# A change to a kernel

A Trainium2 kernel in raw Bass. Each change is traced through the code before it is run; then its result is given, and at the end why.

## The inputs

From the reference program:

~~~python
kernel_name = 'mk_adaln_d1_jaxref_r8_4c14a4'
~~~

The reference program's inputs, by name, type and shape:

~~~text
L0_attn_x: float32 [8, 256, 128]
L0_attn_w_down_q: float32 [64, 128]
L0_attn_w_down_kv: float32 [64, 128]
L0_attn_w_up_q: float32 [1024, 64]
L0_attn_w_up_k: float32 [1024, 64]
L0_attn_w_up_v: float32 [1024, 64]
L0_attn_w_out: float32 [128, 1024]
L0_attn_ln_scale: float32 [128]
L0_attn_ln_bias: float32 [128]
L0_ffn_gate_w: float32 [64, 128]
L0_ffn_gate_bias: float32 [64]
L0_ffn_eg_w: float32 [64, 64, 128]
L0_ffn_eu_w: float32 [64, 64, 128]
L0_ffn_ed_w: float32 [64, 128, 64]
L0_ffn_sg_w: float32 [128, 128]
L0_ffn_su_w: float32 [128, 128]
L0_ffn_sd_w: float32 [128, 128]
L0_c: float32 [8, 128]
L0_wmod: float32 [128, 768]
~~~

## The kernel

This version passes the check below. Parts that the changes do not touch are left out, as marked.

~~~python
from contextlib import ExitStack
from itertools import count
import numpy as np
import concourse.bass as bass
from concourse import mybir
F32 = mybir.dt.float32
F32R = mybir.dt.float32r
ALU = mybir.AluOpType
ACT = mybir.ActivationFunctionType
AX = mybir.AxisListType
ds = bass.ds
P = 128
B, SEQ, D = 8, 256, 128
T = B * SEQ
NT = T // P
CH = 512
NCH = T // CH
H, DH, DL = 16, 64, 64
NP = H // 2
E, INTER, K_EXP = 64, 64, 6
G, K_GRP = 8, 4
NPAIR = 1 + E // 2
WCOL = 512
WVAL = 384
LN_EPS = 1e-5
QK_SCALE = DH ** -0.5
TAKEN = -3e38
FILLER = -2e38
SWAP = [i ^ 1 for i in range(32)]
def bcast(ap, axis, n):
    return ap.unsqueeze(axis).to_broadcast([*ap.shape[:axis], n, *ap.shape[axis:]])
def wait(eng, sem, value):
    if isinstance(value, int) and value <= 0:
        return
    eng.wait_ge(sem, value)
def chunks(eng):
    yield 0
    with eng.Fori(1, NCH - 1) as c:
        yield c
    yield NCH - 1
def batches(eng):
    yield 0
    yield 1
    with eng.Fori(2, B - 1) as b:
        yield b
    yield B - 1
def steps(eng):
    for b in batches(eng):
        for j in range(NP):
            yield b * NP + j, b, j
def later(b, j, by):
    if j + by < 0:
        return None if isinstance(b, int) and b == 0 else (b - 1, j + by + NP)
    if j + by >= NP:
        return None if isinstance(b, int) and b == B - 1 else (b + 1, j + by - NP)
    return b, j + by
def behind(b, by):
    return not isinstance(b, int) or b >= by
def pairs(eng):
    yield 0, 0, 1
    yield 1, 1, 2
    with eng.Fori(1, (NPAIR - 1) // 2) as i:
        yield 2 * i, 0, i + 1
        yield 2 * i + 1, 1, i + 2
    yield NPAIR - 1, 0, None
def adaln_kernel(nc, io, out):
    ctx = ExitStack()
    with ctx:
        attn_mem, ahead_mem, moe_mem = ExitStack(), ExitStack(), ExitStack()
        def sb(name, shape, dt=F32, where=ctx):
            return where.enter_context(nc.sbuf_tensor(name, shape, dt))
        def sem(name):
            return ctx.enter_context(nc.semaphore(name))
        x_sb = sb("x_sb", [P, NT, D])
        mod = sb("mod", [P, B, 6, D])
# ... lines 76 to 78 left out
        w_raw = [sb(f"w_raw{i}", [P, WCOL]) for i in range(2)]
        w_hi = [sb(f"w_hi{i}", [P, WCOL], F32R) for i in range(2)]
# ... lines 81 to 106 left out
        with attn_mem:
            def asb(name, shape, dt=F32, where=attn_mem):
                return sb(name, shape, dt, where)
            cq = asb("cq", [P, T], F32R)
            ckv = asb("ckv", [P, T], F32R)
            ckv_tok = asb("ckv_tok", [P, NT, DL])
            w_up_hi = asb("w_up_hi", [P, 2, H * DH], F32R)
            w_up_lo = asb("w_up_lo", [P, 2, H * DH], F32R)
            w_vo = asb("w_vo", [P, NP, D])
            h0 = asb("h0", [P, NT, D])
            hT = asb("hT", [P, CH])
            hn = asb("hn", [P, 4, D])
            rope = asb("rope", [P, 2, SEQ])
            w_down = asb("w_down", [P, 2, 2 * DL])
            ln_col = asb("ln_col", [P, 2])
            with ahead_mem:
                w_up = asb("w_up", [P, 2, H * DH], where=ahead_mem)
                wv_diag = asb("wv_diag", [P, NP, P], where=ahead_mem)
                wo_t = asb("wo_t", [P, NP, D], where=ahead_mem)
                c_t = asb("c_t", [P, B], where=ahead_mem)
                c_rep = asb("c_rep", [P, B, P], where=ahead_mem)
                w_mod = asb("w_mod", [P, 6 * D], where=ahead_mem)
                gate_sign = asb("gate_sign", [P, B, D], where=ahead_mem)
                gate_size = asb("gate_size", [P, B, D], where=ahead_mem)
            scaled = [asb(f"scaled{i}", [P, CH]) for i in range(2)]
            swapped = [asb(f"swapped{i}", [P, CH]) for i in range(2)]
            qk = [asb(f"qk{i}", [P, CH]) for i in range(4)]
            row_max = [asb(f"row_max{i}", [P, 4]) for i in range(2)]
            neg_max = [asb(f"neg_max{i}", [P, 4]) for i in range(2)]
            row_sum = [asb(f"row_sum{i}", [P, 4]) for i in range(2)]
            inv_sum = [asb(f"inv_sum{i}", [P, 4]) for i in range(2)]
            probs = [asb(f"probs{i}", [P, 4, SEQ]) for i in range(2)]
            probs_t = [asb(f"probs_t{i}", [P, 2, CH]) for i in range(2)]
# ... lines 140 to 143 left out
            def msb(name, shape, dt=F32):
                return sb(name, shape, dt, moe_mem)
            silu_g = [msb(f"silu_g{i}", [P, CH]) for i in range(4)]
            h_u = [msb(f"h_u{i}", [P, CH]) for i in range(4)]
            h_e = [msb(f"h_e{i}", [P, CH]) for i in range(4)]
            h_hi = [msb(f"h_hi{i}", [P, CH], F32R) for i in range(4)]
            h_lo = [msb(f"h_lo{i}", [P, CH], F32R) for i in range(4)]
            y_t = [msb(f"y_t{i}", [P, CH]) for i in range(2)]
            y = [msb(f"y{i}", [P, 4, D]) for i in range(2)]
        ps = ctx.enter_context(nc.psum_tensor("ps", [P, 8, CH], F32))
        hT_ps, tok_ps = ps[:, 2, :], ps[:, 5, :]
        lat_ps = [ps[:, 3 + i, :] for i in range(2)]
        up_ps = [ps[:, i, :] for i in range(2)]
        s_ps = ps[:, 2:4, :].rearrange("p h (c k) -> p (h c) k", c=2)
        t_ps = [ps[:, 4 + i, :] for i in range(2)]
        o_ps = ps[:, 6, :]
        f_ps = ps[:, 7, 0:2 * D]
        side_ps = ps[:, 6, SEQ:2 * SEQ]
        acc = [ps[:, 4 + i, :] for i in range(4)]
        def ring(u, c, r):
            return ps[:, (3 * c + r) % 4, :]
        in_names = ("x", "c_t", "w_mod", "w_down", "w_up", "wv_diag", "wo_t", "ln_col", "rope",
                    "ident", "gate_w", "gate_b")
        in_x = [sem(f"in_x{c}") for c in range(NCH)]
        in_s = {n: sem("in_" + n) for n in in_names[1:]}
        in_w = [sem("in_w_even"), sem("in_w_odd")]
        (c_silu, c_spread, mod_mm, mod_copied, mod_one, w_up_split_hi, w_up_split,
         wvo_mm, wvo_ready) = map(sem, (
            "c_silu", "c_spread", "mod_mm", "mod_copied", "mod_one", "w_up_split_hi", "w_up_split",
            "wvo_mm", "wvo_ready"))
# ... lines 174 to 184 left out
        half_ready, sign_ready, size_ready, gate_ready = map(sem, (
            "half_ready", "sign_ready", "size_ready", "gate_ready"))
# ... lines 187 to 204 left out
        def _(sp):
            sp.dma_start(c_t[:, :], io["c_t"]).then_inc(in_s["c_t"], 16)
            sp.dma_start(w_mod[:, :], io["w_mod"]).then_inc(in_s["w_mod"], 16)
            xv = io["x"].rearrange("(c t p) d -> c p t d", c=NCH, p=P)
            for c in range(NCH):
                sp.dma_start(x_sb[:, 4 * c:4 * c + 4, :], xv[c]).then_inc(in_x[c], 16)
            for name, tile in (("ident", ident), ("ln_col", ln_col), ("w_down", w_down), ("w_up", w_up),
                               ("rope", rope), ("wv_diag", wv_diag), ("wo_t", wo_t),
                               ("gate_w", gate_w)):
                t = tile[(slice(None),) * len(tile.shape)]
                sp.dma_start(t, io[name]).then_inc(in_s[name], 16)
            sp.dma_start(gate_b[:, :], io["gate_b"].to_broadcast([P, E])).then_inc(in_s["gate_b"], 16)
            for p, par, _ in pairs(sp):
                wait(sp, w_split, p - 1)
                sp.dma_start(w_raw[par][:, :], io["w_pairs"][ds(p, 1)].rearrange("o p n -> (o p) n")
                             ).then_inc(in_w[par], 16)
            ov = out.rearrange("(c t p) d -> c p t d", c=NCH, p=P)
            for c in range(NCH):
# ... lines 223 to 226 left out
        def _(pe):
            pe.wait_ge(c_spread, 1)
            pe.wait_ge(in_s["w_mod"], 16)
            for b in range(B):
                mm = pe.matmul(ps[:, b // 2, (b % 2) * 2 * D:(b % 2 + 1) * 2 * D], c_rep[:, b, :],
                               w_mod[:, 0:2 * D], start=True, stop=True)
                if b % 2:
                    mm.then_inc(mod_mm, 1)
            def other_rows(batches):
                for b in batches:
                    if b >= 4:
                        pe.wait_ge(mod_copied, b + 1)
                    pe.matmul(ps[:, 4 + b % 4, :], c_rep[:, b, :], w_mod[:, 2 * D:6 * D], start=True,
                              stop=True).then_inc(mod_mm, 1)
            other_rows(range(4))
            pe.wait_ge(in_s["ident"], 16)
            pe.wait_ge(in_s["w_down"], 16)
            pe.wait_ge(mod_copied, B // 2)
            def project(n, b, j):
                wait(pe, swap_ready, n - 1)
                for half, lat in ((0, cq), (1, ckv)):
                    for w in (w_up_hi, w_up_lo):
                        mm = pe.matmul(up_ps[j % 2][:, half * SEQ:(half + 1) * SEQ],
                                       w[:, half, j * P:(j + 1) * P], lat[:, ds(b * SEQ, SEQ)],
                                       start=(w is w_up_hi), stop=(w is w_up_lo))
                mm.then_inc(up_mm, 1)
            for c in chunks(pe):
                if isinstance(c, int) and c == NCH - 1:
                    pe.wait_ge(cq_ready, 1)
                    pe.wait_ge(ckv_ready, 1)
                    pe.wait_ge(w_up_split, 4)
                    for n in range(3):
                        project(n, 0, n)
                pe.wait_ge(hn_ready, 4 * c + 4)
                for k in range(4):
                    mm = pe.transpose(hT_ps[:, k * P:(k + 1) * P], hn[:, k, :], ident[:, :])
                mm.then_inc(hT_mm, 1)
                if isinstance(c, int) and c == 0:
                    other_rows(range(4, B))
                pe.wait_ge(hT_ready, c + 1)
                if isinstance(c, int) and c == 0:
                    pe.wait_ge(mod_copied, B // 2 + 6)
                wait(pe, cq_ready, c)
                wait(pe, ckv_ready, c)
                wait(pe, ckvt_ready, c)
                pe.matmul(lat_ps[0], w_down[:, 0, :], hT[:, :], start=True, stop=True)
                pe.matmul(lat_ps[1], w_down[:, 1, :], hT[:, :], start=True, stop=True)
                for k in range(4):
                    mm = pe.matmul(tok_ps[:, k * DL:(k + 1) * DL], hT[:, k * P:(k + 1) * P],
                                   w_down[:, 1, 0:DL], start=True, stop=True)
                mm.then_inc(lat_mm, 1)
                if isinstance(c, int) and c == 0:
                    pe.wait_ge(in_s["wv_diag"], 16)
                    pe.wait_ge(in_s["wo_t"], 16)
                    pe.wait_ge(mod_copied, B // 2 + B)
                    for j in range(NP):
                        mm = pe.matmul(ps[:, 6 + j // 4, (j % 4) * D:(j % 4 + 1) * D],
                                       wv_diag[:, j, :], wo_t[:, j, :], start=True, stop=True)
                    mm.then_inc(wvo_mm, 1)
            pe.wait_ge(cq_ready, NCH)
            pe.wait_ge(ckv_ready, NCH)
            pe.wait_ge(ckvt_ready, NCH)
            pe.wait_ge(wvo_ready, 1)
            def score(n, b, j):
                pe.wait_ge(qk_ready, n + 1)
                for h in range(2):
                    wait(pe, exp_done, 4 * n - 2 + 2 * h)
                    r = slice(DH * h, DH * (h + 1))
                    for qh in range(2):
                        mm = pe.matmul(s_ps[:, 2 * h + qh, :], qk[j % 4][r, qh * P:(qh + 1) * P],
                                       qk[j % 4][r, SEQ:2 * SEQ], start=True, stop=True)
                    mm.then_inc(s_mm, 1)
            def turn(n, b, j):
                for h in range(2):
                    pe.wait_ge((probs0_ready, probs1_ready)[h], 2 * n + 2 if h == 0 else n + 1)
                    wait(pe, (t0_copied, t1_copied)[h], n)
                    for kh in range(2):
                        for qh in range(2):
                            at = kh * SEQ + qh * P
                            mm = pe.transpose(t_ps[h][:, at:at + P],
                                              probs[j % 2][:, 2 * h + qh, kh * P:(kh + 1) * P], ident[:, :])
                    mm.then_inc(t_mm, 1)
            def mix(n, b, j):
                pe.wait_ge(t0_copied, n + 1)
                pe.wait_ge(t1_copied, n + 1)
                pe.wait_ge(kv_ready, b + 1)
                wait(pe, mix_ready, n)
                for kh in range(2):
                    for h in range(2):
                        mm = pe.matmul(o_ps[DL * h:DL * (h + 1), 0:SEQ], kv_now[:, kh, :],
                                       probs_t[j % 2][:, h, kh * SEQ:(kh + 1) * SEQ],
                                       start=(kh == 0), stop=(kh == 1))
                mm.then_inc(pv_mm, 1)
            def finish(n, b, j):
                pe.wait_ge(mix_ready, n + 1)
                if j == 0:
                    wait(pe, fin_copied, b)
                for qh in range(2):
                    mm = pe.matmul(f_ps[:, qh * D:(qh + 1) * D], mix_t[j % 2][:, qh * P:(qh + 1) * P],
                                   w_vo[:, j, :], start=(j == 0 and qh == 0), stop=(j == NP - 1),
                                   skip_group_check=True)
                mm.then_inc(fin_mm, 1)
            def h2_turn(b):
                pe.wait_ge(h2_ready, b + 1)
                for k in range(2):
                    mm = pe.transpose(side_ps[:, k * P:(k + 1) * P], h2_now[:, k, :], ident[:, :])
                mm.then_inc(h2t_mm, 1)
            def route(b):
                pe.wait_ge(h2t_ready, b + 1)
                for k in range(2):
                    mm = pe.matmul(side_ps[:, k * E:(k + 1) * E], h2t_now[:, k * P:(k + 1) * P],
                                   gate_w[:, :], start=True, stop=True)
                mm.then_inc(logit_mm, 1)
            def comb_turn(b, to):
                pe.wait_ge(comb2_ready, b + 1)
                for k in range(2):
                    mm = pe.transpose(to[:, k * P:(k + 1) * P], comb_2[:, k, :], ident[:, :])
                mm.then_inc(combt_mm, 1)
            score(0, 0, 0)
            pe.wait_ge(in_s["gate_w"], 16)
            for n, b, j in steps(pe):
                side = None
# ... lines 349 to 369 left out
            route(B - 2)
            def product(bank, w, par, cols, c, first=True, last=True):
                for a, x, k in ((w_hi, h2_hi, 0), (w_hi, h2_lo, 1), (w_lo, h2_hi, 2)):
                    mm = pe.matmul(bank, a[par][:, cols], x[:, c * CH:(c + 1) * CH],
                                   start=(k == 0), stop=(k == 2))
                return mm
            def down(u, c, par, first, last):
                pe.wait_ge(hlo_ready, u + 1)
                wcols = slice(256, 384)
                for a, x, k in ((w_hi, h_hi, 0), (w_hi, h_lo, 1), (w_lo, h_hi, 2)):
                    mm = pe.matmul(acc[c], a[par][:, wcols], x[c][:, :], start=(first and k == 0),
                                   stop=(last and k == 2), skip_group_check=True)
                mm.then_inc(down_mm, 1)
            pe.wait_ge(ones_ready, 2)
            for p, par, _ in pairs(pe):
                shared = isinstance(p, int) and p == 0
                pe.wait_ge(w_split, p + 1)
                for c in range(NCH):
                    u = p * NCH + c
                    wait(pe, he_ready, u - 1)
                    if shared:
                        pe.wait_ge(h2lo_ready, 2 * c + 2)
                    product(ring(u, c, 0), None, par, slice(0, 128), c).then_inc(gate_mm, 1)
                    if shared and c == 2:
                        pe.wait_ge(exp_ready, B - 1)
# ... lines 395 to 397 left out
                    wait(pe, silu_ready, u)
                    product(ring(u, c, 1), None, par, slice(128, 256), c).then_inc(upx_mm, 1)
                    wait(pe, hu_ready, u)
                    if isinstance(p, int) and p == 1:
                        pe.wait_ge(combs_ready, 2 * c + 2)
                    right = ones[:, :] if shared else comb_s[:, c * CH:(c + 1) * CH]
                    pe.matmul(ring(u, c, 2), w_hi[par][:, 384:512], right, start=True,
                              stop=True).then_inc(sel_mm, 1)
                    if shared and c < 2:
                        continue
# ... lines 408 to 415 left out
                    if shared and c == 2:
                        pe.wait_ge(t1_copied, B * NP)
                    down(u - 2, (c - 2) % 4, par if c >= 2 else 1 - par,
                         isinstance(p, int) and u - 2 < NCH, False)
            U = NPAIR * NCH
# ... lines 421 to 429 left out
        def _(dve):
            word = count()
            def wait_by_memset(sem, value):
                dve.wait_ge(sem, value)
                at = next(word) % P
                dve.memset(unused[:, at:at + 1], 0.0)
            def layernorm_stats(src, k0, st, ag, rs, done, tiles=4):
                for k in range(tiles):
                    dve.bn_stats(stats[:, k0 + k, :], src(k)).then_inc(st, 1)
                wait_by_memset(st, tiles * done + tiles)
                for k in range(tiles):
                    dve.bn_aggr(mv[:, k0 + k, :], stats[:, k0 + k, :]).then_inc(ag, 1)
                dve.wait_ge(ag, tiles * done + tiles)
                dve.tensor_scalar(var_eps[:, k0:k0 + tiles], mv[:, k0:k0 + tiles, 1], LN_EPS, None,
                                  ALU.add).then_inc(rs[0], 1)
            def normalise(dst, src, k0, rs, done, ready, tiles=4):
                dve.wait_ge(rs[1], done + 1)
                for k in range(tiles):
                    dve.tensor_scalar(dst(k), src(k), mv[:, k0 + k, 0:1], rstd[:, k0 + k:k0 + k + 1],
                                      ALU.subtract, ALU.mult).then_inc(ready, 1)
            dve.wait_ge(c_silu, 1)
            dve.tensor_copy(c_rep[:, :, :], c_t[:, :].unsqueeze(2).to_broadcast([P, B, P])
                            ).then_inc(c_spread, 1)
            def one_more(batches, row, copied):
                dve.wait_ge(mod_copied, copied)
                dve.tensor_scalar(mod[:, batches, row, :], mod[:, batches, row, :], 1.0, None, ALU.add
                                  ).then_inc(mod_one, 1)
            def latent_low(c):
                for bank, lat, hi, ready in ((0, cq, cq_hi, cq_ready), (1, ckv, ckv_hi, ckv_ready)):
                    dve.wait_ge(hi, c + 1)
                    dve.tensor_tensor(lat[DL:P, ds(c * CH, CH)], lat_ps[bank][DL:P, :],
                                      lat[DL:P, ds(c * CH, CH)], ALU.subtract).then_inc(ready, 1)
            def x_tile(c, k):
                return x_sb[:, ds(c * 4 + k, 1), :]
            def h0_tile(c, k):
                return h0[:, ds(c * 4 + k, 1), :]
            def stats_a(c):
                layernorm_stats(lambda k: x_tile(c, k), 0, st_a, ag_a, rs_a, c)
            def rotate(n, b, j):
                dve.wait_ge(up_mm, n + 1)
                wait(dve, qk_ready, n - 1)
                dve.tensor_tensor(scaled[j % 2][:, :].rearrange("p (a t) -> p a t", a=2),
                                  up_ps[j % 2].rearrange("p (a t) -> p a t", a=2),
                                  bcast(rope[:, 0, :], 1, 2), ALU.mult).then_inc(scaled_ready, 1)
                dve.stream_shuffle(swapped[j % 2][:, :], up_ps[j % 2], SWAP).then_inc(swap_ready, 1)
            dve.wait_ge(in_x[0], 16)
            stats_a(0)
            for c in chunks(dve):
                if isinstance(c, int) and c == NCH - 1:
                    dve.wait_ge(in_s["rope"], 16)
                    for n in range(3):
                        rotate(n, 0, n)
                normalise(lambda k: h0_tile(c, k), lambda k: x_tile(c, k), 0, rs_a, c, nm_a)
                if isinstance(c, int) and c == 0:
                    one_more(slice(0, 2), 1, 1)
                    dve.wait_ge(mod_one, 1)
                dve.wait_ge(nm_a, 4 * c + 4)
                h0c = h0[:, ds(c * 4, 4), :].rearrange("p (b t) d -> p b t d", t=2)
                dve.tensor_tensor(h0c, h0c, bcast(mod[:, ds(c * 2, 2), 1, :], 2, 2), ALU.mult
                                  ).then_inc(ml_a, 1)
                dve.wait_ge(ml_a, c + 1)
                dve.tensor_tensor(h0c, h0c, bcast(mod[:, ds(c * 2, 2), 0, :], 2, 2), ALU.add
                                  ).then_inc(h0_ready, 1)
                wait_by_memset(h0_ready, c + 1)
                layernorm_stats(lambda k: h0_tile(c, k), 4, st_b, ag_b, rs_b, c)
                if isinstance(c, int) and c == 0:
                    for k in range(1, NCH):
                        dve.wait_ge(in_x[k], 16)
                if not (isinstance(c, int) and c > 0):
                    stats_a(c + 1)
                wait(dve, hT_mm, c)
                normalise(lambda k: hn[:, k:k + 1, :], lambda k: h0_tile(c, k), 4, rs_b, c, hn_ready)
                if isinstance(c, int) and c == 0:
                    one_more(slice(2, B), 1, B // 2)
                    dve.wait_ge(mod_one, 2)
                else:
                    latent_low(c - 1)
            one_more(slice(0, B), 4, B // 2 + B)
            for i, a in enumerate((2, 5)):
                gate = mod[:, :, a, :]
                dve.tensor_scalar(gate_sign[:, :, :], gate, 0.0, 0.5, ALU.is_ge, ALU.subtract
                                  ).then_inc(sign_ready, 1)
                dve.wait_ge(sign_ready, i + 1)
                dve.scalar_tensor_tensor(gate_size[:, :, :], gate, 4.0, gate_sign[:, :, :], ALU.mult,
                                         ALU.mult).then_inc(size_ready, 1)
                dve.wait_ge(size_ready, i + 1)
                dve.scalar_tensor_tensor(gate, gate_size[:, :, :], 0.5, gate_sign[:, :, :], ALU.max,
                                         ALU.mult).then_inc(gate_ready, 1)
                dve.wait_ge(gate_ready, i + 1)
            dve.wait_ge(in_w[0], 16)
            dve.tensor_copy(w_hi[0][:, :], w_raw[0][:, :]).then_inc(w_rounded, 1)
            latent_low(NCH - 1)
            def maximum(n, b, j):
                for h in range(2):
                    rows = slice(2 * h, 2 * h + 2)
                    dve.wait_ge(s_mm, 2 * n + h + 1)
                    dve.tensor_reduce(row_max[j % 2][:, rows], s_ps[:, rows, :], AX.X, ALU.max
                                      ).then_inc(max_ready, 1)
                    dve.wait_ge(max_ready, 2 * n + h + 1)
                    dve.tensor_scalar(neg_max[j % 2][:, rows], row_max[j % 2][:, rows], -QK_SCALE, None,
                                      ALU.mult).then_inc(neg_ready, 1)
            def invert(n, b, j):
                dve.wait_ge(exp_done, 4 * n + 4)
                dve.reciprocal(inv_sum[j % 2][:, :], row_sum[j % 2][:, :]).then_inc(inv_ready, 1)
                dve.wait_ge(inv_ready, n + 1)
                for i in range(2):
                    dve.tensor_scalar(probs[j % 2][:, i, :], probs[j % 2][:, i, :],
                                      inv_sum[j % 2][:, i:i + 1], None, ALU.mult).then_inc(probs0_ready, 1)
            def output(b):
                dve.wait_ge(fin_mm, NP * b + NP)
                dve.wait_ge(x2_ready, b + 1)
                dve.tensor_tensor(att_y[:, :, :], f_ps.rearrange("p (t d) -> p t d", t=2),
                                  h0[:, ds(b * 2, 2), :], ALU.add).then_inc(fin_copied, 1)
            def h2_stats(b):
                wait_by_memset(x2_ready, b + 2)
                layernorm_stats(lambda k: x_sb[:, ds(2 * b + k, 1), :], 8, st_c, ag_c, rs_c, b, 2)
            def h2_scale(b):
                wait(dve, h2t_mm, b)
                normalise(lambda k: h2_now[:, k:k + 1, :], lambda k: x_sb[:, ds(2 * b + k, 1), :],
                          8, rs_c, b, nm_c, 2)
            def h2_shift(b):
                dve.wait_ge(nm_c, 2 * b + 2)
                dve.tensor_tensor(h2_now[:, :, :], h2_now[:, :, :],
                                  mod[:, ds(b, 1), 4, :].to_broadcast([P, 2, D]), ALU.mult
                                  ).then_inc(ml_c, 1)
                dve.wait_ge(ml_c, b + 1)
                dve.tensor_tensor(h2_now[:, :, :], h2_now[:, :, :],
                                  mod[:, ds(b, 1), 3, :].to_broadcast([P, 2, D]), ALU.add
                                  ).then_inc(h2_ready, 1)
            sc = scores[:, :, 0:E]
            by_group = sc.rearrange("p t (g e) -> p t g e", g=G)
            def group_scores(b):
                dve.wait_ge(exp_ready, b + 1)
                dve.tensor_scalar(sc, sc, 1.0, None, ALU.add).then_inc(plus_ready, 1)
                dve.wait_ge(plus_ready, b + 1)
                dve.reciprocal(sc, sc).then_inc(sig_ready, 1)
                dve.wait_ge(sig_ready, b + 1)
                dve.tensor_tensor(sc, sc, bcast(gate_b[:, :], 1, 2), ALU.add).then_inc(sc_ready, 1)
                dve.wait_ge(sc_ready, b + 1)
                dve.tensor_reduce(grp[:, :, 0:G], by_group, AX.X, ALU.max).then_inc(gm_ready, 1)
            def take(picked, top, of, n, keep, found, cleared, taken, b):
                for k in range(2):
                    dve.max(top[:, k, :], of[:, k, 0:n]).then_inc(found, 1)
                dve.wait_ge(found, 2 * b + 2)
                dve.memset(top[:, :, keep:8], FILLER).then_inc(cleared, 1)
                wait_by_memset(cleared, b + 1)
                for k in range(2):
                    dve.match_replace(picked[:, k, :], top[:, k, :], of[:, k, :], TAKEN
                                      ).then_inc(taken, 1)
            def choose_groups(b):
                wait_by_memset(gm_ready, b + 1)
                take(grp_chosen, grp_top, grp, G, K_GRP, gtop, gtop_set, gpick, b)
            def mask_groups(b):
                dve.wait_ge(gpick, 2 * b + 2)
                dve.tensor_scalar(grp_mask[:, :, :], grp_chosen[:, :, 0:G], TAKEN, None, ALU.is_equal
                                  ).then_inc(gmask_ready, 1)
                dve.wait_ge(gmask_ready, b + 1)
                dve.tensor_tensor(by_group, by_group,
                                  grp_mask[:, :, :].unsqueeze(3).to_broadcast([P, 2, G, E // G]),
                                  ALU.mult).then_inc(masked_ready, 1)
            def choose_experts(b):
                wait_by_memset(masked_ready, b + 1)
                take(chosen, exp_top, scores, E, K_EXP, etop, etop_set, epick, b)
            def weights_sum(b):
                dve.wait_ge(epick, 2 * b + 2)
                dve.scalar_tensor_tensor(comb[:, :, :], chosen[:, :, 0:E], TAKEN, sc, ALU.is_equal,
                                         ALU.mult).then_inc(comb_ready, 1)
                dve.wait_ge(comb_ready, b + 1)
                dve.tensor_reduce(comb_sum[:, :], comb[:, :, :], AX.X, ALU.add).then_inc(csum_ready, 1)
                dve.wait_ge(csum_ready, b + 1)
                dve.tensor_scalar(comb_sum[:, :], comb_sum[:, :], 1e-8, None, ALU.add).then_inc(ceps, 1)
                dve.wait_ge(ceps, b + 1)
                dve.reciprocal(comb_inv[:, :], comb_sum[:, :]).then_inc(cinv, 1)
            def expert_weights(b):
                dve.wait_ge(cinv, b + 1)
                wait(dve, combt_mm, b)
                for half in range(2):
                    ins = dve.tensor_tensor(comb_2[:, :, half * E:(half + 1) * E], comb[:, :, :],
                                            comb_inv[:, :].unsqueeze(2).to_broadcast([P, 2, E]),
                                            ALU.mult)
                ins.then_inc(comb2_ready, 1)
            def comb_low(b):
                dve.wait_ge(comb_hi, b + 1)
                cs = comb_s[E:P, ds(b * SEQ, SEQ)]
                dve.tensor_tensor(cs, combt_now[E:P, :], cs, ALU.subtract).then_inc(combs_ready, 1)
            maximum(0, 0, 0)
            invert(0, 0, 0)
            dve.wait_ge(in_s["gate_b"], 16)
            dve.wait_ge(filler_ready, 3)
            for n, b, j in steps(dve):
                if later(b, j, 1):
                    maximum(n + 1, *later(b, j, 1))
                for stage, when, by in ((group_scores, 0, 2), (choose_groups, 1, 2),
                                        (mask_groups, 2, 2), (choose_experts, 3, 2),
                                        (weights_sum, 4, 2), (expert_weights, 5, 2),
                                        (h2_shift, 6, 1), (comb_low, 7, 2)):
                    if j == when and behind(b, by):
                        stage(b - by)
                for stage, by in ((rotate, 3), (invert, 1)):
                    if later(b, j, by):
                        stage(n + by, *later(b, j, by))
                for stage, when, by in ((output, 1, 1), (h2_stats, 3, 1), (h2_scale, 5, 1)):
# ... lines 632 to 637 left out
            def round_weights(par, value):
                dve.wait_ge(in_w[par], value)
                dve.tensor_copy(w_hi[par][:, :], w_raw[par][:, :]).then_inc(w_rounded, 1)
            for p, par, loads in pairs(dve):
                for c in range(NCH):
# ... lines 643 to 667 left out
            for c in range(NCH):
                dve.wait_ge(y_mm, c + 1)
                wait(dve, stored, 16 * (c - 1))
                dve.tensor_tensor(y[c % 2][:, :, :].rearrange("p (b t) d -> p b t d", t=2),
                                  ps[:, c, :].rearrange("p (b t d) -> p b t d", t=2, d=D),
                                  bcast(mod[:, 2 * c:2 * c + 2, 5, :], 2, 2), ALU.mult
                                  ).then_inc(y_gated, 1)
                dve.wait_ge(y_gated, c + 1)
# ... lines 676 to 678 left out
        def _(act):
            act.wait_ge(in_s["c_t"], 16)
            act.activation(c_t[:, :], c_t[:, :], ACT.Silu).then_inc(c_silu, 1)
            for k in range(B // 2):
                act.wait_ge(mod_mm, k + 1)
                act.copy(mod[:, 2 * k:2 * k + 2, 0:2, :].rearrange("p b a d -> p b (a d)"),
                         ps[:, k, :].rearrange("p (b d) -> p b d", b=2)).then_inc(mod_copied, 1)
            def other_rows(batches):
                for b in batches:
                    act.wait_ge(mod_mm, B // 2 + b + 1)
                    act.copy(mod[:, b, 2:6, :].rearrange("p a d -> p (a d)"), ps[:, 4 + b % 4, :]
                             ).then_inc(mod_copied, 1)
            act.wait_ge(in_s["w_up"], 16)
            act.copy(w_up_hi[:, :, :], w_up[:, :, :]).then_inc(w_up_split_hi, 1)
            other_rows(range(4))
            act.wait_ge(in_s["ln_col"], 16)
            for c in chunks(act):
                act.wait_ge(hT_mm, c + 1)
                wait(act, lat_mm, c)
                act.activation(hT[:, :], hT_ps, ACT.Identity, bias=ln_col[:, 1:2],
                               scale=ln_col[:, 0:1]).then_inc(hT_ready, 1)
                if isinstance(c, int) and c == 0:
                    other_rows(range(4, B))
                act.wait_ge(lat_mm, c + 1)
                act.copy(cq[:, ds(c * CH, CH)], lat_ps[0]).then_inc(cq_hi, 1)
                act.copy(ckv[:, ds(c * CH, CH)], lat_ps[1]).then_inc(ckv_hi, 1)
                act.copy(ckv_tok[:, ds(c * 4, 4), :], tok_ps[:, 0:4 * DL].rearrange(
                    "p (t d) -> p t d", t=4)).then_inc(ckvt_ready, 1)
                if isinstance(c, int) and c == 0:
                    act.wait_ge(wvo_mm, 1)
                    act.copy(w_vo[:, :, :], ps[:, 6:8, :].rearrange("p a (b d) -> p (a b) d", d=D)
                             ).then_inc(wvo_ready, 1)
            def exponent(n, b, j):
                wait(act, t_mm, 2 * (n - 1))
                wait(act, inv_ready, n - 1)
                for i in range(4):
                    if i % 2 == 0:
                        act.wait_ge(neg_ready, 2 * n + i // 2 + 1)
                    act.activation(probs[j % 2][:, i, :], s_ps[:, i, :], ACT.Exp,
                                   bias=neg_max[j % 2][:, i:i + 1], scale=QK_SCALE,
                                   accum_out=row_sum[j % 2][:, i:i + 1]).then_inc(exp_done, 1)
            def copy_turned(n, b, j):
                wait(act, pv_mm, n - 1)
                for h in range(2):
                    act.wait_ge(t_mm, 2 * n + 1 + h)
                    act.copy(probs_t[j % 2][:, h, :], t_ps[h]).then_inc((t0_copied, t1_copied)[h], 1)
            def copy_mix(n, b, j):
                act.wait_ge(pv_mm, n + 1)
                wait(act, fin_mm, n - 1)
                act.copy(mix_t[j % 2][:, :], o_ps[:, 0:SEQ]).then_inc(mix_ready, 1)
            def copy_h2t(b):
                act.wait_ge(h2t_mm, b + 1)
                wait(act, logit_mm, b)
                wait(act, h2lo_ready, b)
                act.copy(h2t_now[:, :], side_ps).then_inc(h2t_ready, 1)
            def h2_high(b):
                act.wait_ge(h2t_ready, b + 1)
                act.copy(h2_hi[:, ds(b * SEQ, SEQ)], h2t_now[:, :]).then_inc(h2hi_ready, 1)
            def logit_exp(b):
                act.wait_ge(logit_mm, b + 1)
                wait(act, comb2_ready, b)
                act.activation(scores[:, :, 0:E], side_ps[:, 0:2 * E].rearrange("p (t e) -> p t e", e=E),
                               ACT.Exp, scale=-1.0).then_inc(exp_ready, 1)
            def latents_now(n, b):
                wait(act, pv_mm, n)
                act.copy(kv_now[:, :, :], ckv_tok[:, ds(b * 2, 2), :]).then_inc(kv_ready, 1)
            def copy_combt(b, of):
                act.wait_ge(combt_mm, b + 1)
                wait(act, combs_ready, b)
                act.copy(combt_now[:, :], of).then_inc(combt_ready, 1)
            def comb_high(b):
                act.wait_ge(combt_ready, b + 1)
                act.copy(comb_s[:, ds(b * SEQ, SEQ)], combt_now[:, :]).then_inc(comb_hi, 1)
            exponent(0, 0, 0)
            for n, b, j in steps(act):
# ... lines 754 to 772 left out
            def silu(u, c):
                act.wait_ge(gate_mm, u + 1)
                wait(act, hu_ready, u - 3)
                act.activation(silu_g[c][:, :], ring(u, c, 0), ACT.Silu).then_inc(silu_ready, 1)
            def split_high(u, c):
                act.wait_ge(he_ready, u + 1)
                wait(act, down_mm, u - 3)
                act.copy(h_hi[c][:, :], h_e[c][:, :]).then_inc(hhi_ready, 1)
            for p, par, _ in pairs(act):
                first = isinstance(p, int) and p == 0
# ... lines 783 to 797 left out
            for c in range(NCH):
                act.wait_ge(down_mm, (NPAIR - 1) * NCH + c + 1)
                wait(act, y_mm, c - 1)
                act.copy(y_t[c % 2][:, :], acc[c]).then_inc(yt_ready, 1)
        @block.gpsimd
        def _(pool):
# ... lines 804 to 812 left out
            def inverse_root(rs, k0, done, tiles=4):
                pool.wait_ge(rs[0], done + 1)
                at = slice(k0, k0 + tiles)
                pool.tensor_tensor(rstd[:, at], var_eps[:, at], minus_half[:, 0:tiles], ALU.pow
                                   ).then_inc(rs[1], 1)
            def up_low(piece):
                at = (slice(None), piece // 2, slice((piece % 2) * CH, (piece % 2 + 1) * CH))
                pool.tensor_tensor(w_up_lo[at], w_up[at], w_up_hi[at], ALU.subtract
                                   ).then_inc(w_up_split, 1)
            def rotate(n, b, j):
                pool.wait_ge(swap_ready, n + 1)
                sw = swapped[j % 2][:, :].rearrange("p (a t) -> p a t", a=2)
                pool.tensor_tensor(sw, sw, bcast(rope[:, 1, :], 1, 2), ALU.mult).then_inc(sin_done, 1)
                pool.wait_ge(scaled_ready, n + 1)
                pool.wait_ge(sin_done, n + 1)
                wait(pool, s_mm, 2 * (n - 3))
                pool.tensor_tensor(qk[j % 4][:, :], scaled[j % 2][:, :], swapped[j % 2][:, :], ALU.add
                                   ).then_inc(qk_ready, 1)
            inverse_root(rs_a, 0, 0)
            pool.wait_ge(w_up_split_hi, 1)
            up_low(0)
            inverse_root(rs_b, 4, 0)
            for c in range(1, NCH):
                inverse_root(rs_a, 0, c)
                up_low(c)
                if c == NCH - 1:
                    pool.wait_ge(in_s["rope"], 16)
                    for n in range(3):
                        rotate(n, 0, n)
                inverse_root(rs_b, 4, c)
            def normalise(n, b, j):
                pool.wait_ge(inv_ready, n + 1)
                pool.tensor_tensor(probs[j % 2][:, 2:4, :], probs[j % 2][:, 2:4, :],
                                   inv_sum[j % 2][:, 2:4].unsqueeze(2).to_broadcast([P, 2, SEQ]), ALU.mult
                                   ).then_inc(probs1_ready, 1)
            def residual(b):
                pool.wait_ge(gate_ready, 1)
                pool.wait_ge(fin_copied, b + 1)
                pool.tensor_tensor(att_y[:, :, :], att_y[:, :, :],
                                   mod[:, ds(b, 1), 2, :].to_broadcast([P, 2, D]), ALU.mult
                                   ).then_inc(gated, 1)
                pool.wait_ge(gated, b + 1)
                pool.tensor_tensor(x_sb[:, ds(b * 2, 2), :], att_y[:, :, :], x_sb[:, ds(b * 2, 2), :],
                                   ALU.add).then_inc(x2_ready, 1)
            def h2_low(b):
                pool.wait_ge(h2hi_ready, b + 1)
                cols = ds(b * SEQ, SEQ)
                pool.tensor_tensor(h2_lo[:, cols], h2t_now[:, :], h2_hi[:, cols], ALU.subtract
                                   ).then_inc(h2lo_ready, 1)
            def weights_low(p, par):
                pool.wait_ge(w_rounded, p + 1)
                pool.tensor_tensor(w_lo[par][:, 0:WVAL], w_raw[par][:, 0:WVAL], w_hi[par][:, 0:WVAL],
                                   ALU.subtract).then_inc(w_split, 1)
            weights_low(0, 0)
            normalise(0, 0, 0)
            for n, b, j in steps(pool):
                for stage, by in ((rotate, 3), (normalise, 1)):
                    at = later(b, j, by)
                    if at:
                        stage(n + by, *at)
                if j == 2 and behind(b, 1):
                    residual(b - 1)
                if j == 4 and behind(b, 1):
                    inverse_root(rs_c, 8, b - 1, 2)
                if j == 0 and behind(b, 2):
                    h2_low(b - 2)
            residual(B - 1)
            h2_low(B - 2)
            inverse_root(rs_c, 8, B - 1, 2)
            def split_low(u, c):
                pool.wait_ge(hhi_ready, u + 1)
                wait(pool, down_mm, u - 3)
                pool.tensor_tensor(h_lo[c][:, :], h_e[c][:, :], h_hi[c][:, :], ALU.subtract
                                   ).then_inc(hlo_ready, 1)
            for p, par, loads in pairs(pool):
                for c in range(NCH):
                    if isinstance(p, int) and p == 0 and c == 2:
                        h2_low(B - 1)
                    split_low(p * NCH + c, c)
                    if c == 1 and loads is not None:
                        weights_low(p + 1, 1 - par)
def rope_tables():
    inv = 1.0 / 10000.0 ** (np.arange(0, DH, 2, dtype=np.float32) / DH)
    f = np.outer(np.arange(SEQ, dtype=np.float32), inv)
    cos = np.concatenate([np.cos(f), np.cos(f)], -1)[:, ::2]
    sin = np.concatenate([np.sin(f), np.sin(f)], -1)[:, ::2]
    feat = np.arange(P) % DH
    sign = np.where(feat % 2 == 0, -1.0, 1.0).astype(np.float32)
    return np.stack([cos[:, feat // 2].T, sin[:, feat // 2].T * sign[:, None]], 1).astype(np.float32)
def kernel(**inputs):
# ... lines 903 to 939 left out
    for name, v in f.items():
        v = np.ascontiguousarray(v)
        arrays["in_" + name] = v
        io[name] = nc.dram_tensor("in_" + name, v.shape, F32, kind="ExternalInput").ap()
    out = nc.dram_tensor("out_0", (T, D), F32, kind="ExternalOutput").ap()
# ... lines 945 to 948 left out
~~~

## The check

Each version is built for the chip and then run in the instruction-level simulator with its race detector on. The run must end, and the outputs must be finite and agree with the reference within bounds. A version can fail by a data race, a semaphore race, a deadlock, NaN or inf, wrong values, a read of memory that it has not written, or a refusal by the build. The simulator fills memory that was never written with NaN and refuses most reads of bytes that still belong to an earlier tile. The race detector takes semaphore waits and drains, with what follows from them, as order. Queue order serves between TensorE's matmuls and transposes, except in the row-tile case below; on another engine it does not order a compute instruction's write after an earlier compute instruction's read, whatever the distance. It also counts as data races, when nothing orders them, two engines on one PSUM bank and 32-partition quadrant, reads included; two matmuls from different row tiles of one tiling mode into one bank and quadrant; and two Pool instructions in which different Q7 cores both read or both write the same 16 partitions, the cores being counted from each operand's start partition. A wait on an engine's compute instruction covers its earlier compute instructions. Most reads of SBUF or PSUM bytes last written under another tensor's name are refused, padding included.

## Change 1, to the kernel above

~~~diff
--- before.py
+++ after.py
@@ -119,6 +119,8 @@
             rope = asb("rope", [P, 2, SEQ])
             w_down = asb("w_down", [P, 2, 2 * DL])
             ln_col = asb("ln_col", [P, 2])
+            gate_sign = asb("gate_sign", [P, B, D])
+            gate_size = asb("gate_size", [P, B, D])
             with ahead_mem:
                 w_up = asb("w_up", [P, 2, H * DH], where=ahead_mem)
                 wv_diag = asb("wv_diag", [P, NP, P], where=ahead_mem)
@@ -126,8 +128,6 @@
                 c_t = asb("c_t", [P, B], where=ahead_mem)
                 c_rep = asb("c_rep", [P, B, P], where=ahead_mem)
                 w_mod = asb("w_mod", [P, 6 * D], where=ahead_mem)
-                gate_sign = asb("gate_sign", [P, B, D], where=ahead_mem)
-                gate_size = asb("gate_size", [P, B, D], where=ahead_mem)
             scaled = [asb(f"scaled{i}", [P, CH]) for i in range(2)]
             swapped = [asb(f"swapped{i}", [P, CH]) for i in range(2)]
             qk = [asb(f"qk{i}", [P, CH]) for i in range(4)]
@@ -152,6 +152,7 @@
             y = [msb(f"y{i}", [P, 4, D]) for i in range(2)]
         ps = ctx.enter_context(nc.psum_tensor("ps", [P, 8, CH], F32))
         hT_ps, tok_ps = ps[:, 2, :], ps[:, 5, :]
+        rows_ps = [ps[:, i, :] for i in (4, 5, 6, 7, 0, 1, 6, 7)]
         lat_ps = [ps[:, 3 + i, :] for i in range(2)]
         up_ps = [ps[:, i, :] for i in range(2)]
         s_ps = ps[:, 2:4, :].rearrange("p h (c k) -> p (h c) k", c=2)
@@ -234,9 +235,9 @@
                     mm.then_inc(mod_mm, 1)
             def other_rows(batches):
                 for b in batches:
-                    if b >= 4:
+                    if b >= 6:
                         pe.wait_ge(mod_copied, b + 1)
-                    pe.matmul(ps[:, 4 + b % 4, :], c_rep[:, b, :], w_mod[:, 2 * D:6 * D], start=True,
+                    pe.matmul(rows_ps[b], c_rep[:, b, :], w_mod[:, 2 * D:6 * D], start=True,
                               stop=True).then_inc(mod_mm, 1)
             other_rows(range(4))
             pe.wait_ge(in_s["ident"], 16)
@@ -251,21 +252,17 @@
                                        start=(w is w_up_hi), stop=(w is w_up_lo))
                 mm.then_inc(up_mm, 1)
             for c in chunks(pe):
-                if isinstance(c, int) and c == NCH - 1:
-                    pe.wait_ge(cq_ready, 1)
-                    pe.wait_ge(ckv_ready, 1)
-                    pe.wait_ge(w_up_split, 4)
-                    for n in range(3):
-                        project(n, 0, n)
                 pe.wait_ge(hn_ready, 4 * c + 4)
                 for k in range(4):
                     mm = pe.transpose(hT_ps[:, k * P:(k + 1) * P], hn[:, k, :], ident[:, :])
                 mm.then_inc(hT_mm, 1)
-                if isinstance(c, int) and c == 0:
-                    other_rows(range(4, B))
+                if isinstance(c, int) and c == NCH - 1:
+                    pe.wait_ge(w_up_split, 4)
+                    for n in range(3):
+                        project(n, 0, n)
                 pe.wait_ge(hT_ready, c + 1)
                 if isinstance(c, int) and c == 0:
-                    pe.wait_ge(mod_copied, B // 2 + 6)
+                    pe.wait_ge(mod_copied, B // 2 + 2)
                 wait(pe, cq_ready, c)
                 wait(pe, ckv_ready, c)
                 wait(pe, ckvt_ready, c)
@@ -276,6 +273,8 @@
                                    w_down[:, 1, 0:DL], start=True, stop=True)
                 mm.then_inc(lat_mm, 1)
                 if isinstance(c, int) and c == 0:
+                    other_rows(range(4, B))
+                if isinstance(c, int) and c == NCH - 1:
                     pe.wait_ge(in_s["wv_diag"], 16)
                     pe.wait_ge(in_s["wo_t"], 16)
                     pe.wait_ge(mod_copied, B // 2 + B)
@@ -286,7 +285,6 @@
             pe.wait_ge(cq_ready, NCH)
             pe.wait_ge(ckv_ready, NCH)
             pe.wait_ge(ckvt_ready, NCH)
-            pe.wait_ge(wvo_ready, 1)
             def score(n, b, j):
                 pe.wait_ge(qk_ready, n + 1)
                 for h in range(2):
@@ -319,6 +317,8 @@
                 mm.then_inc(pv_mm, 1)
             def finish(n, b, j):
                 pe.wait_ge(mix_ready, n + 1)
+                if isinstance(b, int) and b == 0 and j == 0:
+                    pe.wait_ge(wvo_ready, 1)
                 if j == 0:
                     wait(pe, fin_copied, b)
                 for qh in range(2):
@@ -475,10 +475,6 @@
             dve.wait_ge(in_x[0], 16)
             stats_a(0)
             for c in chunks(dve):
-                if isinstance(c, int) and c == NCH - 1:
-                    dve.wait_ge(in_s["rope"], 16)
-                    for n in range(3):
-                        rotate(n, 0, n)
                 normalise(lambda k: h0_tile(c, k), lambda k: x_tile(c, k), 0, rs_a, c, nm_a)
                 if isinstance(c, int) and c == 0:
                     one_more(slice(0, 2), 1, 1)
@@ -504,21 +500,27 @@
                     dve.wait_ge(mod_one, 2)
                 else:
                     latent_low(c - 1)
-            one_more(slice(0, B), 4, B // 2 + B)
-            for i, a in enumerate((2, 5)):
+            dve.wait_ge(in_s["rope"], 16)
+            for n in range(3):
+                rotate(n, 0, n)
+            latent_low(NCH - 1)
+            def gates(j):
+                i = j // 3
+                a = (2, 5)[i]
                 gate = mod[:, :, a, :]
-                dve.tensor_scalar(gate_sign[:, :, :], gate, 0.0, 0.5, ALU.is_ge, ALU.subtract
-                                  ).then_inc(sign_ready, 1)
-                dve.wait_ge(sign_ready, i + 1)
-                dve.scalar_tensor_tensor(gate_size[:, :, :], gate, 4.0, gate_sign[:, :, :], ALU.mult,
-                                         ALU.mult).then_inc(size_ready, 1)
-                dve.wait_ge(size_ready, i + 1)
-                dve.scalar_tensor_tensor(gate, gate_size[:, :, :], 0.5, gate_sign[:, :, :], ALU.max,
-                                         ALU.mult).then_inc(gate_ready, 1)
-                dve.wait_ge(gate_ready, i + 1)
-            dve.wait_ge(in_w[0], 16)
-            dve.tensor_copy(w_hi[0][:, :], w_raw[0][:, :]).then_inc(w_rounded, 1)
-            latent_low(NCH - 1)
+                if j % 3 == 0:
+                    dve.wait_ge(mod_copied, B // 2 + B)
+                    dve.tensor_scalar(gate_sign[:, :, :], gate, 0.0, 0.5, ALU.is_ge, ALU.subtract
+                                      ).then_inc(sign_ready, 1)
+                elif j % 3 == 1:
+                    dve.wait_ge(sign_ready, i + 1)
+                    dve.scalar_tensor_tensor(gate_size[:, :, :], gate, 4.0, gate_sign[:, :, :],
+                                             ALU.mult, ALU.mult).then_inc(size_ready, 1)
+                else:
+                    dve.wait_ge(size_ready, i + 1)
+                    dve.scalar_tensor_tensor(gate, gate_size[:, :, :], 0.5, gate_sign[:, :, :],
+                                             ALU.max, ALU.mult).then_inc(gate_ready, 1)
+                    dve.wait_ge(gate_ready, i + 1)
             def maximum(n, b, j):
                 for h in range(2):
                     rows = slice(2 * h, 2 * h + 2)
@@ -619,6 +621,15 @@
             for n, b, j in steps(dve):
                 if later(b, j, 1):
                     maximum(n + 1, *later(b, j, 1))
+                if isinstance(b, int) and b == 0:
+                    if j < 6:
+                        gates(j)
+                    elif j == 6:
+                        one_more(slice(0, B), 4, B // 2 + B)
+                        dve.wait_ge(mod_one, 3)
+                    else:
+                        dve.wait_ge(in_w[0], 16)
+                        dve.tensor_copy(w_hi[0][:, :], w_raw[0][:, :]).then_inc(w_rounded, 1)
                 for stage, when, by in ((group_scores, 0, 2), (choose_groups, 1, 2),
                                         (mask_groups, 2, 2), (choose_experts, 3, 2),
                                         (weights_sum, 4, 2), (expert_weights, 5, 2),
@@ -686,7 +697,7 @@
             def other_rows(batches):
                 for b in batches:
                     act.wait_ge(mod_mm, B // 2 + b + 1)
-                    act.copy(mod[:, b, 2:6, :].rearrange("p a d -> p (a d)"), ps[:, 4 + b % 4, :]
+                    act.copy(mod[:, b, 2:6, :].rearrange("p a d -> p (a d)"), rows_ps[b]
                              ).then_inc(mod_copied, 1)
             act.wait_ge(in_s["w_up"], 16)
             act.copy(w_up_hi[:, :, :], w_up[:, :, :]).then_inc(w_up_split_hi, 1)
@@ -697,14 +708,14 @@
                 wait(act, lat_mm, c)
                 act.activation(hT[:, :], hT_ps, ACT.Identity, bias=ln_col[:, 1:2],
                                scale=ln_col[:, 0:1]).then_inc(hT_ready, 1)
-                if isinstance(c, int) and c == 0:
-                    other_rows(range(4, B))
                 act.wait_ge(lat_mm, c + 1)
                 act.copy(cq[:, ds(c * CH, CH)], lat_ps[0]).then_inc(cq_hi, 1)
                 act.copy(ckv[:, ds(c * CH, CH)], lat_ps[1]).then_inc(ckv_hi, 1)
                 act.copy(ckv_tok[:, ds(c * 4, 4), :], tok_ps[:, 0:4 * DL].rearrange(
                     "p (t d) -> p t d", t=4)).then_inc(ckvt_ready, 1)
                 if isinstance(c, int) and c == 0:
+                    other_rows(range(4, B))
+                if isinstance(c, int) and c == NCH - 1:
                     act.wait_ge(wvo_mm, 1)
                     act.copy(w_vo[:, :, :], ps[:, 6:8, :].rearrange("p a (b d) -> p (a b) d", d=D)
                              ).then_inc(wvo_ready, 1)
@@ -829,17 +840,17 @@
                 pool.tensor_tensor(qk[j % 4][:, :], scaled[j % 2][:, :], swapped[j % 2][:, :], ALU.add
                                    ).then_inc(qk_ready, 1)
             inverse_root(rs_a, 0, 0)
-            pool.wait_ge(w_up_split_hi, 1)
-            up_low(0)
             inverse_root(rs_b, 4, 0)
             for c in range(1, NCH):
                 inverse_root(rs_a, 0, c)
+                if c == 1:
+                    pool.wait_ge(w_up_split_hi, 1)
+                    up_low(0)
                 up_low(c)
-                if c == NCH - 1:
-                    pool.wait_ge(in_s["rope"], 16)
-                    for n in range(3):
-                        rotate(n, 0, n)
                 inverse_root(rs_b, 4, c)
+            pool.wait_ge(in_s["rope"], 16)
+            for n in range(3):
+                rotate(n, 0, n)
             def normalise(n, b, j):
                 pool.wait_ge(inv_ready, n + 1)
                 pool.tensor_tensor(probs[j % 2][:, 2:4, :], probs[j % 2][:, 2:4, :],
@@ -863,13 +874,14 @@
                 pool.wait_ge(w_rounded, p + 1)
                 pool.tensor_tensor(w_lo[par][:, 0:WVAL], w_raw[par][:, 0:WVAL], w_hi[par][:, 0:WVAL],
                                    ALU.subtract).then_inc(w_split, 1)
-            weights_low(0, 0)
             normalise(0, 0, 0)
             for n, b, j in steps(pool):
                 for stage, by in ((rotate, 3), (normalise, 1)):
                     at = later(b, j, by)
                     if at:
                         stage(n + by, *at)
+                if j == NP - 1 and isinstance(b, int) and b == 0:
+                    weights_low(0, 0)
                 if j == 2 and behind(b, 1):
                     residual(b - 1)
                 if j == 4 and behind(b, 1):
~~~

### Trace

1. Hunks in order.
- `gate_sign`, `gate_size` move from `ahead_mem` to `attn_mem`; every `ahead_mem` tensor shifts up by 8 KiB, and so do `scaled`, `swapped`, `qk` and the rest.
- `rows_ps` uses banks 4,5,6,7,0,1,6,7; PE `other_rows` waits on `mod_copied` only for b ≥ 6.
- PE: `project(0..2)` moves behind the c=3 transposes and loses the `cq_ready`/`ckv_ready` ≥ 1 waits; the c=0 wait becomes `mod_copied` ≥ 6; `other_rows(4..7)` follows the c=0 latents; the wvo matmuls (banks 6,7) move to c=3; the `wvo_ready` wait moves into the first `finish`.
- DVE: `rotate(0..2)` moves after the chunk loop; `gates`, `one_more` row 4 and the `w_hi[0]` copy move into the b=0 steps.
- ACT: copies read `rows_ps[b]`; `other_rows(4..7)` at the end of c=0; the `w_vo` copy at c=3.
- Pool: `up_low(0)` moves to c=1; `rotate` after the loop; `weights_low(0,0)` to b=0, j=7.

2. `mod_copied` counts: 1..4 are banks 0..3, then b gives 5+b. For b=4,5 PE writes banks 0,1, read by copies 1 and 2; `pe.wait_ge(mod_copied, B // 2)` is earlier. For b=6 the wait is ≥ 7, the copy of b=2 from bank 6; for b=7 it is ≥ 8, bank 7. At c=0 the latents write banks 3,4,5 and wait ≥ 6, which covers b=0 (bank 4) and b=1 (bank 5). These reuses are ordered.

3. `project` at c=3 writes banks 0,1, read by copies 9 and 10. ACT issues them before its c=1 `hT` activation, and PE waited `hT_ready` ≥ 2 at c=1; a wait on an engine's compute instruction covers its earlier compute instructions. `project` reads `cq`, `ckv` columns 0:256; `wait(pe, cq_ready, c)` and `wait(pe, ckv_ready, c)` at c=1 already gave ≥ 1. Closed.

4. Deadlock? `project(2)` waits `swap_ready` ≥ 1. DVE reaches `rotate(0)` after `latent_low(2)`, which needs `cq_hi` ≥ 3 from the c=2 latents, done earlier. `rotate(0)` needs `up_mm` ≥ 1, `rotate(1)` ≥ 2. `rotate(2)` needs `qk_ready` ≥ 1; Pool has finished `inverse_root(rs_b, 4, 3)` before DVE's last `normalise`, so Pool `rotate(0)` runs. PE then passes `hT_ready` ≥ 4 and `cq_ready` ≥ 3. `latent_low(3)` gives the final counts of 4. `up_low(0)` at c=1 needs only ACT's early copy. No cycle shows.

5. Aliasing: `scaled`, `swapped`, `qk`, `probs` are allocated after `ahead_mem` closes. How the allocator places them is not printed; the offsets below assume stack reuse from the base of `ahead_mem`. Bytes per partition: `w_up` 0–8192, `wv_diag` 8192–12288, `wo_t` 12288–16384, `c_t` 16384–16416, `c_rep` 16416–20512, `w_mod` 20512–23584. On top: `scaled` 0–4096, `swapped` 4096–8192, `qk0` 8192–10240, `qk1` 10240–12288, `qk2` 12288–14336, `qk3` 14336–16384, small rows from 16384, `probs0` above them. Under this layout the old `gate_sign` at 23584 lay under `probs1`/`probs_t`; the change moves it out of that region while moving its use into the steps, which fits the reuse.

6. `scaled`/`swapped` over `w_up`: readers are ACT's `w_up_hi` copy and Pool's `up_low`. DVE `rotate(0)` waits `up_mm` ≥ 1, and `project` follows `pe.wait_ge(w_up_split, 4)`. Ordered.

7. `qk0`, `qk1` over `wv_diag`, `qk2` over `wo_t`. Writer: `pool.tensor_tensor(qk[j % 4]...)`. Readers: the wvo matmuls `wv_diag[:, j, :], wo_t[:, j, :]`. In the old order the wvo matmuls ran at c=0, ahead of `project`, so `up_mm` → `swap_ready` → Pool ordered the overwrite after them. Now PE order at c=3 is: transposes, `project(0)`, `project(1)`, `project(2)`, latents, wvo.
Pool `rotate(0)` waits `swap_ready` ≥ 1, `scaled_ready` ≥ 1, `sin_done` ≥ 1; `wait(pool, s_mm, -6)` is skipped. None of these follows `wvo_mm`.

8. Is the read ordered after the write instead? PE before wvo waits `swap_ready` ≥ 1 (DVE `rotate(0)`, upstream of the `qk0` write), `hT_ready` ≥ 4, `cq_ready`/`ckv_ready`/`ckvt_ready` ≥ 3, `in_s["wv_diag"]`, `in_s["wo_t"]`, `mod_copied` ≥ 12. None follows `qk_ready`; that wait first appears in `score`, after wvo. So the `qk0` write and the `wv_diag` reads are unordered in both directions. In time, Pool needs two 512-column ops after `swap_ready`, while PE runs four project matmuls, two 512-column fp32 latent matmuls and four small ones, then wvo; either may come first.

9. Is the `qk0` write ordered after the DMA that fills `wv_diag`? Pool waits `in_s["rope"]` only; `wv_diag` is a later DMA with its own semaphore. The Trainium skill, "DMA: Bandwidth & Descriptors", states that only the full completion count shows that a DMA's data has all landed. In the old code PE's wait on `in_s["wv_diag"]` at c=0 preceded `project`; now it comes after. So the `qk0` write is also unordered with the DMA write of those bytes. This pair is unordered on every schedule and is met at the `qk0` write, before any wvo read can see bytes named `qk0`.

10. Banks 6,7 at the attention start. ACT copies `w_vo` before `exponent(0)`. `mix(0)` writes bank 6 after `t0_copied` ≥ 1, an ACT instruction issued after that copy, so it is covered. `finish` waits `wvo_ready` before bank 7. Banks 2,3 in `score(0)` follow the waits on `cq_ready` ≥ 4 and `hT_ready` ≥ 4. `probs0` over `c_rep` is written after `s_mm`, after all `c_rep` reads on PE.

11. DVE `gates`: j=0 waits `mod_copied` ≥ 12; each stage waits on the previous; j=2 waits `gate_ready` ≥ 1 before j=3 rewrites `gate_sign`. `gate_sign` is written before its first read. `residual` waits `gate_ready` ≥ 1 for row 2. `one_more` is the third increment, matching `mod_one` ≥ 3, ahead of `h2_shift` at b=1. `weights_low(0,0)` at j=7 waits `w_rounded` ≥ 1, given at DVE j=7 after `maximum(8)`, which needs Pool `rotate(8)` from j=5. No cycle. The first attention-loop lines for PE and ACT are left out.

12. Weighing: the forecast is a data race on the bytes of `wv_diag`, where Pool's first `qk0` write is ordered neither with the DMA fill nor with PE's wvo reads, now at c=3. It rests on stack reuse of `ahead_mem`, whose layout the old ordering fits. Second is a refused read of `wv_diag` bytes already written as `qk0`, possible only if the write is not flagged first and wins the schedule. No deadlock was found.

Verdict before the run: it fails with a data race (chance of passing: 6 in 100).

### Result

The version failed with a data race.

~~~text
RaceCondition: Single-core race (core 0)
WRITE(qk0) without proper synchronization with prior op READ(wv_diag) which is PE instruction #69, but this WRITE is only synchronized with PE instructions through #54.
Prior Instruction I-206 :  PE Matmult wait:S[mod_copied]>=12 out=[dt.float32@ps_set+3072:[[4096, 128], [1, 128]]] in=[dt.float32@wo_t_set:[[1024, 128], [1, 128]], dt.float32@wv_diag_set:[[1024, 128], [1, 128]]] start_tensor_calc=True stop_tensor_calc=True tile_size=(128, 128) tile_position=(0, 0) 
Current Instruction I-4268 :  PL TensorTensor wait:S[sin_done]>=1 out=[dt.float32@qk0_set:[[512, 128], [1, 512]]] in=[dt.float32@scaled0_set:[[512, 128], [1, 512]], dt.float32@swapped0_set:[[512, 128], [1, 512]]] op=AluOpType.add  update:S[qk_ready]++1
~~~

## Trying a fix

Steps 7 and 8 found this fault: PL I-4268 writes `qk0` over `wv_diag`, read by PE instruction #69 (I-206), while Pool is synchronized with PE only through #54. The repair must give Pool a wait on `wvo_mm`, which also covers the DMA fill and `qk2` over `wo_t`.

~~~diff
--- before.py
+++ after.py
@@ -850,4 +850,5 @@
                 inverse_root(rs_b, 4, c)
             pool.wait_ge(in_s["rope"], 16)
+            pool.wait_ge(wvo_mm, 1)
             for n in range(3):
                 rotate(n, 0, n)
~~~

Every `qk` write now follows the last `wv_diag` and `wo_t` read, and PE's waits on both DMAs. The risk is a cycle: PE reaches those matmuls needing only `swap_ready` of 1, `hT_ready` of 4, the latents at 3 and `mod_copied` of 12; DVE's `rotate(0)` and `latent_low(2)` precede its wait on `qk_ready`, so none appears. The left-out attention lines or another hidden overlap remain a modest risk. Chance of passing: 88 in 100.

The patched version passed the check.

The run confirms that the added wait on `wvo_mm` closes the race and no cycle appears; on a chip the patched version was not run. It cures the fault, giving up the overlap of Pool's first rotations with the work up to `wvo_mm`. "Needing only" is false: PE also waits on `hn_ready` ≥ 16, `w_up_split` ≥ 4 and the DMA semaphores of `wv_diag` and `wo_t`. "Must" is too strict: a wait on `wvo_ready`, which ACT raises after its own wait on `wvo_mm`, would order the write as well. The wait also holds back the first `swapped` multiply; directly before the `qk` add would do.

## Why change 1 failed

The rule comes from the check: a write after another engine's read needs a chain of semaphore waits. In the passing kernel the matmuls on `wv_diag` and `wo_t` ran at `c == 0`, ahead of `project`, so the chain back through `up_mm` covered them.

A chip is exposed too (not run): the Trainium skill, "Trainium Architecture — The Big Picture", states that engines synchronize only through semaphores, so `w_vo` could be computed from `qk` data.

The trace in hindsight. Steps 7 and 8 decided it. Step 8's "PE runs four project matmuls" is only a lower bound: after `swap_ready` ≥ 1 that holds for `project(2)`, but `project(1)` is unordered with it, so up to eight remain. Step 5 rested on a guess of stack reuse; the message confirms that `qk0` overlaps `wv_diag`, though not the other offsets. It also settles step 8's open schedule: the read came first in that run, so the refused read did not occur. Step 9's DMA pair was not the one reported, and no run shows it separately; the patched version orders it too, since PE waits on `in_s["wv_diag"]` before the matmuls that `wvo_mm` counts. Steps 10 and 11 rested partly on left-out loop lines.

To carry over. When a read of a tensor from a closed allocation scope is moved later in an engine's program, find which later tensors reuse its bytes and check that their first writer waits, directly or through a chain, on that read's new position.
